# A change to a kernel

A Trainium2 kernel in raw Bass. Each change is traced through the code before it is run; then its result is given, and at the end why.

## The inputs

From the reference program:

~~~python
kernel_name = 'mk_xattn_ffn_d4_seqx_r8_3420c0'
~~~

The reference program's inputs, by name, type and shape:

~~~text
x: float32 [4, 256, 256]
ctx_512: float32 [4, 64, 64]
L0_xattn_Wq: float32 [256, 256]
L0_xattn_Wkv_expand: float32 [512, 64]
L0_xattn_Wout: float32 [256, 256]
L0_ffn_wg: float32 [256, 8]
L0_ffn_W: float32 [8, 256, 256]
L0_ffn_b: float32 [8, 256]
L1_xattn_Wq: float32 [2048, 256]
L1_xattn_w_kc_q: float32 [16, 128, 192]
L1_xattn_w_kc_kv: float32 [16, 128, 64]
L1_xattn_W_qr: float32 [16, 192, 64]
L1_xattn_W_kr: float32 [16, 64, 64]
L1_xattn_Wo: float32 [256, 2048]
L1_ffn_w_gate_up: float32 [2048, 256]
L1_ffn_w_proj: float32 [256, 1024]
L2_xattn_Wq: float32 [2048, 256]
L2_xattn_w_kc_q: float32 [16, 128, 192]
L2_xattn_w_kc_kv: float32 [16, 128, 64]
L2_xattn_W_qr: float32 [16, 192, 64]
L2_xattn_W_kr: float32 [16, 64, 64]
L2_xattn_Wo: float32 [256, 2048]
L2_ffn_router_w: float32 [8, 256]
L2_ffn_gate_up_proj: float32 [8, 256, 1024]
L2_ffn_down_proj: float32 [8, 512, 256]
L2_ffn_shared_gate_w: float32 [256, 512]
L2_ffn_shared_up_w: float32 [256, 512]
L2_ffn_shared_down_w: float32 [512, 256]
L3_xattn_Wq: float32 [2048, 256]
L3_xattn_w_kc_q: float32 [16, 128, 192]
L3_xattn_w_kc_kv: float32 [16, 128, 64]
L3_xattn_W_qr: float32 [16, 192, 64]
L3_xattn_W_kr: float32 [16, 64, 64]
L3_xattn_Wo: float32 [256, 2048]
L3_ffn_gate_w: float32 [64, 256]
L3_ffn_gate_bias: float32 [64]
L3_ffn_w_up_shared: float32 [256, 512]
L3_ffn_w_down_shared: float32 [512, 256]
L3_ffn_w1_experts: float32 [64, 256, 128]
L3_ffn_w2_experts: float32 [64, 128, 256]
~~~

## The kernel

This version passes the check below. Parts that the changes do not touch are left out, as marked.

~~~python
from contextlib import ExitStack
import numpy as np
import concourse.bass as bass
from concourse import mybir
ALU = mybir.AluOpType
ACT = mybir.ActivationFunctionType
F32 = mybir.dt.float32
BF16 = mybir.dt.bfloat16
AX_X = mybir.AxisListType.X
P = 128
NB, SEQ, D = 4, 256, 256
TOK = NB * SEQ
NT = TOK // P
KC = D // P
NH, HL = 16, 64
HP = NH // 2
DC = 64
BANK = 512
EPS = 1e-5
BIG = 3.0e38
MARK = -3.3e38
CREDIT = 2
def done(k):
    return k + 3
# ... lines 25 to 42 left out
class Mem:
# ... lines 44 to 50 left out
    def sb(self, name, shape, dt=F32):
        return self.ctx.enter_context(self.nc.sbuf_tensor(f"{self.tag}_{name}", shape, dt))
    def ps(self, name, shape, dt=F32):
        return self.ctx.enter_context(self.nc.psum_tensor(f"{self.tag}_{name}", shape, dt))
    def sem(self, name):
        return self.sems.new(f"{self.tag}_{name}")
# ... lines 57 to 72 left out
def prepare_context(nc, a, G):
    with Mem(nc, "ctx") as t:
        ctx2 = t.sb("ctx2", [P, 2, DC])
        half = t.sb("half", [P, 2, DC])
        rope = t.sb("rope", [P, 2, DC])
        dup = t.sb("dup", [P, 2, 2, DC])
        ps = t.ps("ps", [P, 2, P])
        ps0 = t.ps("ps0", [P, 2, P])
        loaded, rows_ready, turned, kept = (t.sem(n) for n in ("loaded", "rows", "turned", "kept"))
        with nc.Block() as block:
# ... lines 83 to 95 left out
            def _(dve):
# ... lines 97 to 99 left out
                cos = rope[:, 0:1, :].to_broadcast([P, 2, DC])
                sin = rope[:, 1:2, :].to_broadcast([P, 2, DC])
# ... lines 102 to 125 left out
def fold_layer0(nc, a, G, S, PV):
    with Mem(nc, "fold0") as u:
        wq = u.sb("wq", [P, 2, D])
# ... lines 129 to 133 left out
        ps = u.ps("ps", [P, 4, 2 * NB * HL])
        ps2 = u.ps("ps2", [P, 4, BANK])
        loaded, made, kept, spread, mul, saved = (u.sem(n) for n in ("loaded", "made", "kept", "spread", "mul", "saved"))
        with nc.Block() as block:
# ... lines 138 to 172 left out
            def _(dve):
                dve.wait_ge(loaded, 64)
                for c in range(4):
# ... lines 176 to 180 left out
                    for b in range(NB):
                        k3 = kvT[:, c, b * HL:(b + 1) * HL].unsqueeze(1).to_broadcast([P, 8, HL])
                        ins = nc.vector.tensor_tensor(bd[:, c, b], k3, m3, ALU.mult)
# ... lines 184 to 202 left out
def fold_latent(nc, L, a, G, S, PV):
    C = [0, 512, 768, 896, 1024, 1536]
    with Mem(nc, f"fold{L}") as u:
        wa = u.sb("wa", [P, 2, C[-1]])
        wb = u.sb("wb", [DC, 2, 512])
        krT = u.sb("krT", [P, NB * HL])
        Gw = u.sb("Gw", [P, P])
        MT = u.sb("MT", [P, D])
        Nw = u.sb("Nw", [P, D])
# ... lines 212 to 214 left out
        f_ps = u.ps("f_ps", [P, 2, BANK])
        d_ps = u.ps("d_ps", [P, 2, BANK])
        loaded = [u.sem("loaded0"), u.sem("loaded1")]
        kr_g, n_made, m_made, pv_made, s_made = (u.sem(n) for n in ("kr_g", "n_made", "m_made", "pv_made", "s_made"))
        kr_g_kept, n_kept, m_kept, pv_kept, s0_kept, s1_kept = (
            u.sem(n) for n in ("kr_g_kept", "n_kept", "m_kept", "pv_kept", "s0_kept", "s1_kept"))
        with nc.Block() as block:
# ... lines 222 to 230 left out
            def _(pe):
                for s in (kr_g, n_made, m_made, pv_made, s_made):
                    pe.sem_inc(s, CREDIT)
                with pe.Fori(0, HP // 2) as i:
                    for p in range(2):
                        j = i * 2 + p
                        wq = wa[:, p, C[0]:C[1]].rearrange("k (h i) -> k h i", h=2)
                        kcq = wa[:, p, C[1]:C[2]].rearrange("q (h k) -> q h k", h=2)
                        qr = wa[:, p, C[2]:C[3]].rearrange("q (h r) -> q h r", h=2)
                        kv = wa[:, p, C[3]:C[4]].rearrange("k (h d) -> k h d", h=2)
                        wo = wa[:, p, C[4]:C[5]].rearrange("k (h o) -> k h o", h=2)
                        kcq2 = wb[:, p, 0:256].rearrange("q (h k) -> q h k", h=2)
                        qr2 = wb[:, p, 256:384].rearrange("q (h r) -> q h r", h=2)
                        wkr = wb[:, p, 384:512]
                        pe.wait_ge(loaded[p], (i + 1) * 32)
# ... lines 246 to 257 left out
                        pe.wait_ge(m_kept, done(j - 1))
                        for h in range(2):
                            mm = nc.tensor.matmul(c_ps[64 * h:64 * h + 64, 0:D], Gw[:, 64 * h:64 * h + 64], wq[:, h], start=True, stop=True)
                        mm.then_inc(m_made, 1)
                        pe.wait_ge(n_kept, done(j))
                        pe.wait_ge(pv_kept, done(j - 1))
                        for b in range(NB):
                            mm = nc.tensor.matmul(f_ps[:, b // 2, (b % 2) * D:(b % 2 + 1) * D], G.kbd[:, b, :], Nw[:], start=True, stop=True)
                        mm.then_inc(pv_made, 1)
                        pe.wait_ge(m_kept, done(j))
# ... lines 268 to 274 left out
            def keep_scores(copy, j, h):
                src = d_ps[:, h, :].rearrange("p (c l) -> p c l", l=HL)
                dst = S[:, :, :, bass.ds(j * 2 + h, 1), :].rearrange("p c b h l -> p (c b) (h l)")
                return copy(dst, src)
            @block.scalar
            def _(act):
                for s in (kr_g_kept, m_kept, s0_kept):
                    act.sem_inc(s, CREDIT)
                with act.Fori(0, HP // 2) as i:
                    for p in range(2):
# ... lines 285 to 288 left out
                        nc.scalar.copy(Gw[:], ab_ps[:, 256:384]).then_inc(kr_g_kept, 1)
                        act.wait_ge(m_made, done(j))
                        nc.scalar.copy(MT[:], c_ps[:, 0:D]).then_inc(m_kept, 1)
                        act.wait_ge(s_made, done(j))
                        keep_scores(nc.scalar.copy, j, 0).then_inc(s0_kept, 1)
            @block.vector
            def _(dve):
                for s in (n_kept, pv_kept, s1_kept):
                    dve.sem_inc(s, CREDIT)
                with dve.Fori(0, HP // 2) as i:
                    for p in range(2):
                        j = i * 2 + p
                        dve.wait_ge(n_made, done(j))
                        dve.wait_ge(pv_made, done(j - 1))
                        nc.vector.tensor_copy(Nw[:], e_ps[:, 0:D]).then_inc(n_kept, 1)
                        dve.wait_ge(pv_made, done(j))
                        nc.vector.tensor_copy(PV[:, :, bass.ds(j, 1), :].rearrange("p b j o -> p (b j) o"),
                                              f_ps[:].rearrange("p c (b o) -> p (c b) o", b=2)).then_inc(pv_kept, 1)
                        dve.wait_ge(s_made, done(j))
                        keep_scores(nc.vector.tensor_copy, j, 1).then_inc(s1_kept, 1)
def attend(nc, L, G, S, PV, SC=None, causal=None):
    X = G.X
    with Mem(nc, f"att{L}") as u:
# ... lines 312 to 318 left out
        s_ps = u.ps("s_ps", [P, 2, NH * HL])
# ... lines 320 to 322 left out
        normed, turned, xT_ready, scored, shifted, exped, probs, p_turned, pT_ready, attended, added = (u.sem(n) for n in names)
        stats_ready, inv_ready = u.sem("stats_ready"), u.sem("inv_ready")
        ahead = SC is None
        with nc.Block() as block:
            @block.tensor
            def _(pe):
                for s in (turned, scored, p_turned, attended):
                    pe.sem_inc(s, CREDIT)
# ... lines 331 to 336 left out
                def score(t, p, b):
                    pe.wait_ge(xT_ready, done(t))
                    pe.wait_ge(shifted, done(t - 2))
                    for half in range(2):
                        for c in range(KC):
                            rhs = S[:, c, b, 8 * half:8 * half + 8, :].rearrange("p q h l -> p (q h l)")
                            mm = nc.tensor.matmul(s_ps[:, p, half * BANK:(half + 1) * BANK], xT[:, p, c * P:(c + 1) * P],
                                                  rhs, start=c == 0, stop=c == KC - 1)
                    mm.then_inc(scored, 1)
# ... lines 346 to 368 left out
            def _(dve):
                for s in (normed, shifted, probs, added, stats_ready):
                    dve.sem_inc(s, CREDIT)
# ... lines 372 to 380 left out
                def add(t):
                    xt = X[:, bass.ds(t, 1), :].rearrange("p n d -> p (n d)")
                    dve.wait_ge(attended, done(t))
                    nc.vector.tensor_tensor(xt, xt, o_ps[:, 0:D], ALU.add).then_inc(added, 1)
# ... lines 385 to 389 left out
                def tile(t, p, i, last):
                    if ahead:
                        dve.wait_ge(scored, done(t))
# ... lines 393 to 395 left out
                    if causal is not None and p == 0:
                        sm(nc.vector.tensor_tensor(s, s, causal[:].unsqueeze(1).to_broadcast([P, NH, HL]), ALU.add))
                    sm(nc.vector.tensor_reduce(mx[:, p, :], s, AX_X, ALU.max))
                    dve.wait_ge(p_turned, done(t - 2))
                    nc.vector.tensor_tensor(E[:, p], s, mx[:, p, :].unsqueeze(2).to_broadcast([P, NH, HL]),
# ... lines 401 to 404 left out
                    sm(nc.vector.tensor_reduce(mx[:, p, :], E[:, p], AX_X, ALU.add))
# ... lines 406 to 408 left out
                    nc.vector.tensor_tensor(E[:, p], E[:, p], mx[:, p, :].unsqueeze(2).to_broadcast([P, NH, HL]),
                                            ALU.mult).then_inc(probs, 1)
                    if not isinstance(t, int) or t > 0:
                        add(t - 1)
                pairs(dve, NT, tile)
                add(NT - 1)
                dve.wait_ge(added, done(NT - 1))
            @block.gpsimd
            def _(pool):
                if ahead:
                    link = Chain(pool)
                    pool.sem_inc(inv_ready, CREDIT)
                    def invert(t, p, i, last):
                        pool.wait_ge(stats_ready, done(t))
                        inverse_std(nc, link, small[:, p, :], G.power).then_inc(inv_ready, 1)
                    pairs(pool, NT, invert)
            @block.scalar
            def _(act):
                for s in (xT_ready, exped, pT_ready):
                    act.sem_inc(s, CREDIT)
                def keep_x(t, p):
                    act.wait_ge(turned, done(t))
                    act.wait_ge(scored, done(t - 2))
                    nc.scalar.copy(xT[:, p, :], x_ps[:, 0:D]).then_inc(xT_ready, 1)
                if ahead:
                    keep_x(0, 0)
                    keep_x(1, 1)
                def tile(t, p, i, last):
                    act.wait_ge(shifted, done(t))
                    nc.scalar.activation(E[:, p], E[:, p], ACT.Exp).then_inc(exped, 1)
                    if ahead and last is False:
                        keep_x(t + 2, p)
                    act.wait_ge(p_turned, done(t))
                    act.wait_ge(attended, done(t - 2))
# ... lines 443 to 576 stand in the diff
        w = u.sb("w", [P, CH, BANK])
        ones = u.sb("ones", [P, P], BF16)
        wb = u.sb("wb", [P, 4, BANK], BF16)
        ab = u.sb("ab", [P, 2, BANK], BF16)
        sc = u.sb("sc", [P, 2, BANK], BF16)
        minus_q = u.sb("minus_q", [P, 2, BANK], BF16)
        above = u.sb("above", [P, BANK], BF16)
        below = u.sb("below", [P, BANK], BF16)
        edge = u.sb("edge", [P, BANK])
        step = u.sb("step", [P, 2, BANK], BF16)
        res = u.sb("res", [P, 2, BANK], BF16)
        ps = u.ps("ps", [P, 2, BANK])
        names = ("loaded", "ones_set", "ready", "summed", "marked", "quantised", "widened", "stored")
        loaded, ones_set, ready, summed, marked, quantised, widened, stored = (u.sem(n) for n in names)
        with nc.Block() as block:
            @block.sync
            def _(sp):
                sp.dma_start(w[:, 0:8].rearrange("p (e c) x -> p e c x", e=2), a["L1_gu"].rearrange("e c p k g f -> p e c (k g f)")).then_inc(loaded, 16)
                sp.dma_start(w[:, 8:12].rearrange("p c x -> p (c x)").rearrange("p (e c x) -> p e c x", e=2, c=4),
                             a["L1_down"].rearrange("e c p o -> p e c o")).then_inc(loaded, 16)
                sp.wait_ge(widened, CH)
                sp.dma_start(gu_dst.rearrange("e c p k g f -> p e c (k g f)"), w[:, 0:8].rearrange("p (e c) x -> p e c x", e=2)).then_inc(stored, 16)
                sp.dma_start(down_dst.rearrange("e c p o -> p e c o"),
                             w[:, 8:12].rearrange("p c x -> p (c x)").rearrange("p (e c x) -> p e c x", e=2, c=4)).then_inc(stored, 16)
                sp.wait_ge(stored, 32)
            @block.scalar
            def _(act):
                link = Chain(act)
                def start(n):
                    if n >= 4:
                        act.wait_ge(quantised, n - 3)
                    link(nc.scalar.copy(wb[:, n % 4, :], w[:, n, :]))
                    if n >= 2:
                        act.wait_ge(summed, n - 1)
                    nc.scalar.activation(ab[:, n % 2, :], wb[:, n % 4, :], ACT.Abs).then_inc(ready, 1)
                act.wait_ge(loaded, 32)
                start(0)
                start(1)
                for n in range(CH):
# ... lines 616 to 618 left out
                    nc.scalar.copy(w[:, n, :], res[:, n % 2, :]).then_inc(widened, 1)
# ... lines 620 to 654 left out
def rms_scale(nc, G, squares, inv):
    H1 = 1024
    with Mem(nc, "rms") as u:
        ones = u.sb("ones", [P, 1])
        ps = u.ps("ps", [P, NT])
        ready, summed, scaled, raised = (u.sem(n) for n in ("ready", "summed", "scaled", "raised"))
        with nc.Block() as block:
            @block.vector
            def _(dve):
                nc.vector.memset(ones[:], 1.0).then_inc(ready, 1)
                dve.wait_ge(summed, 1)
                nc.vector.tensor_scalar(inv[:], ps[:], 1.0 / H1, float(np.finfo(np.float32).eps), ALU.mult, ALU.add).then_inc(scaled, 1)
# ... lines 667 to 673 left out
            def _(pool):
                pool.wait_ge(scaled, 1)
                nc.gpsimd.tensor_tensor(inv[:], inv[:], G.power[:, 0:1].to_broadcast([P, NT]), ALU.pow).then_inc(raised, 1)
                pool.wait_ge(raised, 1)
def normalise_all(nc, tag, G, XT, xn=None):
    with Mem(nc, tag) as u:
        small = u.sb("small", [P, NT, 9])
        xn = xn or u.sb("xn", [P, NT, D])
        ps = u.ps("ps", [P, NT, BANK])
        stats_ready, inv_ready, normed, turned, kept = (u.sem(n) for n in ("stats", "inv", "normed", "turned", "kept"))
        with nc.Block() as block:
            @block.vector
            def _(dve):
# ... lines 687 to 689 left out
                for t in range(NT):
                    ins = nc.vector.bn_aggr(small[:, t, 6:8], small[:, t, 0:6])
                ins.then_inc(stats_ready, 1)
# ... lines 693 to 696 left out
            def _(pool):
# ... lines 698 to 701 left out
                nc.gpsimd.tensor_tensor(inv, inv, G.power[:, 0:1].to_broadcast([P, NT]), ALU.pow).then_inc(inv_ready, 1)
# ... lines 703 to 710 left out
            def _(act):
                for t in range(NT):
                    act.wait_ge(turned, t + 1)
                    nc.scalar.copy(XT[:, :, t * P:(t + 1) * P], ps[:, t, 0:D].rearrange("p (c x) -> p c x", c=KC)).then_inc(kept, 1)
                act.wait_ge(kept, NT)
def route(nc, tag, G, XT, w, E, kind, chosen, sel):
    GR, GS = 8, E // 8
    k = 6 if kind == "group" else 1
    with Mem(nc, tag) as u:
# ... lines 720 to 730 left out
        ps_bank = u.ps("ps", [P, BANK])
        ps = ps_bank[:, 0:NT * E].rearrange("p (t e) -> p t e", t=NT)
        logits, shifted, exped = (u.sem(n) for n in ("logits", "shifted", "exped"))
        def bc(ap, n):
            return ap.unsqueeze(2).to_broadcast([P, NT, n])
        def choose(link, padded, n, replaced, tops, mask):
            for t in range(NT):
                ins = nc.vector.max(tops[:, t, :], padded[:, t, :])
            link(ins)
            for t in range(NT):
                ins = nc.vector.match_replace(replaced[:, t, :], tops[:, t, :], padded[:, t, :], MARK)
            link(ins)
            link(nc.vector.tensor_scalar(mask, replaced[:, :, 0:n], MARK, None, ALU.is_equal))
        with nc.Block() as block:
# ... lines 745 to 755 left out
            def _(dve):
# ... lines 757 to 765 left out
                else:
                    nc.vector.tensor_scalar(val[:], lg[:], -1.0, None, ALU.mult).then_inc(shifted, 1)
# ... lines 768 to 775 left out
                if kind == "group":
                    link(nc.vector.tensor_tensor(lg[:], val[:], G.bias[:].unsqueeze(1).to_broadcast([P, NT, E]), ALU.add))
                    for t in range(NT):
                        for g in range(GR):
                            ins = nc.vector.max(gtop[:, t, g, :], lg[:, t, g * GS:(g + 1) * GS])
# ... lines 781 to 797 left out
def add_transposed(nc, tag, G, o_ps, scale_of=None):
# ... lines 799 to 828 left out
def dispatch(nc, tag, G, E, K, NTL, chosen, comb, slot, weight, expert_row):
    with Mem(nc, tag) as u:
# ... lines 831 to 841 left out
        st_ps = u.ps("st", [P, BANK])
# ... lines 843 to 847 left out
        with nc.Block() as block:
# ... lines 849 to 863 left out
            def _(dve):
# ... lines 865 to 882 left out
                for t in range(NT):
                    ins = nc.vector.max(top[:, t, :], at[:, t, :])
# ... lines 885 to 929 left out
def expert_tiles(nc, L, kind, G, E, NTL, xs, ys, wa, wb, expert_row):
    F = {"linear": 0, "relu2": P, "glu": 4 * P}[kind]
    FC = F // P
# ... lines 933 to 935 left out
    with Mem(nc, f"tiles{L}") as u:
# ... lines 937 to 949 left out
        loaded = [u.sem(f"loaded{s}") for s in range(4)]
# ... lines 951 to 971 left out
        with nc.Block() as block:
# ... lines 973 to 985 left out
            def _(pe):
# ... lines 987 to 991 left out
                def load_experts(i):
                    if isinstance(i, int):
                        lo, hi = max(0, i - 3), min(NTL, i + 3)
                        src = expert_row[0:1, lo:hi]
                    else:
                        lo, hi = 0, 6
# ... lines 998 to 1091 left out
def glu_experts(nc, L, E, G, XT, gu_dram, down_dram, o_ps, squares=None, beside=None):
    FC = 4
    with Mem(nc, f"glu{L}") as u:
# ... lines 1095 to 1103 left out
        loaded = [u.sem(f"loaded{c}") for c in range(FC)]
        with nc.Block() as block:
# ... lines 1106 to 1168 left out
            def _(dve):
# ... lines 1170 to 1174 left out
                def expert(e, last):
                    for q in range(8):
# ... lines 1177 to 1180 left out
                        if squares is not None:
                            dve.wait_ge(squared, done(s))
                            half = squares[:, h * BANK:(h + 1) * BANK]
# ... lines 1184 to 1188 left out
def relu2_experts(nc, E, G, XT, w1_dram, w2_dram, o_ps, beside=None):
    SL = 4
    with Mem(nc, "moe") as u:
# ... lines 1192 to 1197 left out
        loaded = [u.sem(f"loaded{s}") for s in range(SL)]
        with nc.Block() as block:
# ... lines 1200 to 1202 left out
            def _(sp):
                with sp.Fori(0, E // SL) as i:
                    for p in range(SL):
                        e = i * SL + p
                        sp.wait_ge(folded, e + 1)
                        sp.dma_start(w1[:, p], w1_dram[bass.ds(e, 1)].rearrange("e p c f -> p (e c) f")).then_inc(loaded[p], 16)
                        sp.dma_start(w2[:, p], w2_dram[bass.ds(e, 1)].rearrange("e p o -> p (e o)")).then_inc(loaded[p], 16)
            @block.tensor
            def _(pe):
                pe.sem_inc(hidden, CREDIT)
                pe.sem_inc(folded, SL)
# ... lines 1214 to 1218 left out
                def make(e, s, n):
                    pe.wait_ge(loaded[s], n)
# ... lines 1221 to 1247 left out
            def _(act):
                act.sem_inc(relued, CREDIT)
# ... lines 1250 to 1256 left out
            def _(dve):
                nc.vector.memset(zero[:], 0.0).then_inc(zeroed, 1)
                dve.sem_inc(acted, CREDIT)
                with dve.Fori(0, E // SL) as i:
                    for s in range(SL):
                        e, p = i * SL + s, s % 2
                        dve.wait_ge(relued, done(e))
                        nc.vector.tensor_tensor(r[:, p, :], r[:, p, :], r[:, p, :], ALU.mult).then_inc(acted, 1)
def program(nc, a, out):
    sems = Mem.sems = Semaphores(nc)
    G = Mem(nc, "g")
    with G:
        G.ident = G.sb("ident", [P, P])
        G.power = G.sb("power", [P, 2])
        G.X = G.sb("X", [P, NT, D])
        G.ctxT = G.sb("ctxT", [DC, NB * HL])
        G.kT = G.sb("kT", [P, NB * HL])
        G.kbd = G.sb("kbd", [P, NB, 2 * HL])
        G.tri = G.sb("tri", [P, P])
        G.iota = G.sb("iota", [P, 1])
        G.router = {L: G.sb(f"router{L}", [P, KC, E]) for L, E in ((0, 8), (2, 8), (3, 64))}
        G.bias = G.sb("bias", [P, 64])
        prepare_context(nc, a, G)
        with Mem(nc, "L0a") as m:
            S = m.sb("S", [P, KC, NB, NH, HL])
            PV = m.sb("PV", [P, NB, HP, D])
            causal = m.sb("causal", [P, HL])
            cl = m.sem("cl")
# ... lines 1285 to 1288 left out
        G.scattered = G.ctx.enter_context(nc.semaphore("scattered"))
        G.got = [G.ctx.enter_context(nc.semaphore(f"got{t}")) for t in range(NT)]
        G.scatters = G.gathers = 0
        xs = {L: nc.dram_tensor(f"xs{L}", (n * P, D), F32, kind="Internal").ap() for L, n in ((0, 16), (2, 16), (3, 112))}
        ys = {L: nc.dram_tensor(f"ys{L}", (n * P, D), F32, kind="Internal").ap() for L, n in ((0, 16), (2, 16), (3, 112))}
        zeros = G.sb("zeros", [P, D])
        zeroed = G.sem("zeroed")
        cleared = {L: G.ctx.enter_context(nc.semaphore(f"cleared{L}")) for L in xs}
        nc.vector.memset(zeros[:], 0.0).then_inc(zeroed, 1)
        nc.sync.wait_ge(zeroed, 1)
        for L, n in ((0, 16), (2, 16), (3, 112)):
            for c in range(0, n, 16):
                nc.sync.dma_start(xs[L][c * P:(c + 16) * P, :].rearrange("(n p) d -> p n d", p=P),
                                  zeros[:].unsqueeze(1).to_broadcast([P, 16, D])).then_inc(cleared[L], 16)
        def routed(L, E, K, NTL, kind, wa_shape, wa_dram, wb_shape, wb_dram, shared):
            with Mem(nc, f"f{L}") as m:
# ... lines 1305 to 1307 left out
                with Mem(nc, f"g{L}") as w:
                    wa = w.sb("wa", wa_shape)
                    wb = w.sb("wb", wb_shape)
                    w_loaded, scaled = w.sem("w_loaded"), w.sem("scaled")
                    with Mem(nc, f"h{L}") as n:
                        XT = n.sb("XT", [P, KC, TOK])
# ... lines 1314 to 1323 left out
                        def scatter(pool):
                            pool.wait_ge(cleared[L], NTL)
                            if L == 2:
                                for t in range(NT):
                                    nc.gpsimd.tensor_scalar(xn[:, t, :], xn[:, t, :], weight[:, t:t + 1], None, ALU.mult).then_inc(scaled, 1)
# ... lines 1329 to 1350 left out
        with Mem(nc, "L1a") as m:
            SC = m.sb("SC", [P, NT, NH, HL])
            PV = m.sb("PV", [P, NB, HP, D])
            with Mem(nc, "L1x") as x:
                XT = x.sb("XT", [P, KC, TOK])
# ... lines 1356 to 1361 left out
        with Mem(nc, "L1f") as m:
            XT = m.sb("XT", [P, KC, TOK])
# ... lines 1364 to 1371 left out
        for L in (2, 3):
            sems.recycle()
            with Mem(nc, f"L{L}a") as m:
                S = m.sb("S", [P, KC, NB, NH, HL])
                PV = m.sb("PV", [P, NB, HP, D])
                fold_latent(nc, L, a, G, S, PV)
                attend(nc, L, G, S, PV)
# ... lines 1379 to 1383 left out
        written = G.sem("written")
        nc.sync.dma_start(out.rearrange("(n p) d -> p n d", p=P), G.X[:]).then_inc(written, 16)
        nc.sync.wait_ge(written, 16)
def rope_tables(length, dim):
    inv = (1.0 / 10000.0 ** (np.arange(0, dim, 2, dtype=np.float32) / np.float32(dim))).astype(np.float32)
    f = np.arange(length, dtype=np.float32)[:, None] * inv[None, :]
    return np.repeat(np.sin(f), 2, axis=-1).astype(np.float32), np.repeat(np.cos(f), 2, axis=-1).astype(np.float32)
def lay_out(inp):
    a = {"x": inp["x"].reshape(TOK, D), "ctx_512": inp["ctx_512"].reshape(NB * HL, DC)}
    a["c_ident"] = np.eye(P, dtype=np.float32)
    sin, cos = rope_tables(HL, DC)
    sign = np.concatenate([-np.ones(DC // 2), np.ones(DC // 2)]).astype(np.float32)
    a["c_rope_k"] = np.stack([np.concatenate([cos, cos]), np.concatenate([sin * sign, sin * sign])])
    a["c_head_mask"] = (np.arange(P)[:, None] // 16 == np.arange(8)[None]).astype(np.float32)
    a["c_causal"] = np.where(np.arange(HL)[None] <= np.arange(P)[:, None], 0.0, -1e30).astype(np.float32)
    a["L0_wkvT"] = inp["L0_xattn_Wkv_expand"].T
    a["L0_xattn_Wq"] = inp["L0_xattn_Wq"]
    a["L0_woutT"] = inp["L0_xattn_Wout"].T
    a["L0_ffn_wg"] = inp["L0_ffn_wg"]
    a["L0_w"] = inp["L0_ffn_W"].reshape(8, D, KC, P).transpose(3, 0, 2, 1).reshape(P, -1)
    a["L0_b"] = inp["L0_ffn_b"].reshape(1, -1)
    a["c_tri"] = np.triu(np.ones((P, P), np.float32), 1)
    a["c_iota"] = np.arange(P, dtype=np.float32)[:, None]
    def pair(x, rows):
        r, h, c = x.shape
        return x.reshape(r, HP, 2, c).transpose(1, 0, 2, 3).reshape(HP, rows, 2 * c)
    for L in (1, 2, 3):
        w = {k: inp[f"L{L}_xattn_{k}"] for k in ("Wq", "w_kc_q", "w_kc_kv", "W_qr", "W_kr", "Wo")}
        wq = pair(w["Wq"].reshape(NH, P, D).transpose(1, 0, 2), P)
        kcq = w["w_kc_q"].transpose(2, 0, 1)
        qr = w["W_qr"].transpose(1, 0, 2)
        kv = pair(w["w_kc_kv"].transpose(1, 0, 2), P)
# ... lines 1416 to 1435 stand in the diff
        return w.reshape(e, KC, P, 2, f // P, P).transpose(0, 4, 2, 1, 3, 5)
    wg = inp["L1_ffn_w_gate_up"].reshape(2, 2, 512, D).transpose(0, 1, 3, 2)
    a["L1_gu"] = gate_up(wg[0], wg[1])
    a["L1_down"] = inp["L1_ffn_w_proj"].T.reshape(2, 4, P, D)
    a["L2_router"] = inp["L2_ffn_router_w"].T
    g2 = inp["L2_ffn_gate_up_proj"]
    a["L2_gu"] = g2.reshape(8, KC, P, 1024).transpose(2, 0, 1, 3).reshape(P, -1)
    a["L2_down"] = inp["L2_ffn_down_proj"].reshape(8, 4, P, D).transpose(2, 0, 1, 3).reshape(P, -1)
    a["L2_gu_shared"] = gate_up(inp["L2_ffn_shared_gate_w"][None], inp["L2_ffn_shared_up_w"][None])
    a["L2_down_shared"] = inp["L2_ffn_shared_down_w"].reshape(1, 4, P, D)
    a["L3_router"] = inp["L3_ffn_gate_w"].T
    a["L3_ffn_gate_bias"] = inp["L3_ffn_gate_bias"]
    a["L3_w1"] = inp["L3_ffn_w1_experts"].reshape(64, KC, P, P).transpose(2, 0, 1, 3).reshape(P, -1)
    a["L3_w2"] = inp["L3_ffn_w2_experts"].transpose(1, 0, 2).reshape(P, -1)
    a["L3_w1_shared"] = inp["L3_ffn_w_up_shared"].reshape(KC, P, 4, P).transpose(2, 1, 0, 3)
    a["L3_w2_shared"] = inp["L3_ffn_w_down_shared"].reshape(4, P, D)
    return a
def kernel(**inputs):
    import concourse.bacc as bacc
    from concourse.bass_utils import run_bass_kernel_spmd
    nc = bacc.Bacc("TRN2", target_bir_lowering=False, num_devices=1)
    arrays, aps = {}, {}
    for name, value in lay_out({k: np.asarray(v) for k, v in inputs.items()}).items():
        value = np.ascontiguousarray(value)
        arrays[f"in_{name}"] = value
        aps[name] = nc.dram_tensor(f"in_{name}", value.shape, mybir.dt.from_np(value.dtype), kind="ExternalInput").ap()
    out = nc.dram_tensor("out_0", (TOK, D), F32, kind="ExternalOutput").ap()
    program(nc, aps, out)
    r = run_bass_kernel_spmd(nc, [arrays], core_ids=[0])
    return r.results[0]["out_0"].reshape(NB, SEQ, D)
~~~

## The check

Each version is built for the chip and then run in the instruction-level simulator with its race detector on. The run must end, and the outputs must be finite and agree with the reference within bounds. A version can fail by a data race, a semaphore race, a deadlock, NaN or inf, wrong values, a read of memory that it has not written, or a refusal by the build. The simulator fills memory that was never written with NaN and refuses most reads of bytes that still belong to an earlier tile. The race detector takes semaphore waits and drains, with what follows from them, as order. Queue order serves between TensorE's matmuls and transposes, except in the row-tile case below; on another engine it does not order a compute instruction's write after an earlier compute instruction's read, whatever the distance. It also counts as data races, when nothing orders them, two engines on one PSUM bank and 32-partition quadrant, reads included; two matmuls from different row tiles of one tiling mode into one bank and quadrant; and two Pool instructions in which different Q7 cores both read or both write the same 16 partitions, the cores being counted from each operand's start partition. A wait on an engine's compute instruction covers its earlier compute instructions. Most reads of SBUF or PSUM bytes last written under another tensor's name are refused, padding included.

## Change 1, to the kernel above

~~~diff
--- before.py
+++ after.py
@@ -443,134 +443,162 @@
                     nc.scalar.copy(pT[:, p], p_ps[:]).then_inc(pT_ready, 1)
                 pairs(act, NT, tile)
 def roped_scores(nc, a, G, XT, SC, PV):
-    C = [0, 512, 1024, 1152, 1664, 2048]
+    CW = [0, 1024, 1792, 2048, 3072, 3840]
+    GROUPS, STEPS, PIECES = 4, 6, 11
     with Mem(nc, "fold1") as u:
-        wa = u.sb("wa", [P, 2, C[-1]])
-        wb = u.sb("wb", [DC, 2, P])
-        tab = u.sb("tab", [P, 3, SEQ])
-        krT = u.sb("krT", [P, NB * HL])
-        Nw = u.sb("Nw", [P, D])
-        W2 = u.sb("W2", [P, 2, 3, NB * HL])
-        M = u.sb("M", [P, 2, KC, 2, P])
-        y = u.sb("y", [P, 3, TOK])
-        kn_ps = u.ps("kn_ps", [P, BANK])
-        m_ps = u.ps("m_ps", [P, KC, D])
-        w_ps = u.ps("w_ps", [P, 4, NB * HL])
-        q_ps = u.ps("q_ps", [P, 2, BANK])
-        s_ps = u.ps("s_ps", [P, NT, HL])
-        f_ps = u.ps("f_ps", [P, 2, D])
+        wa = u.sb("wa", [P, 2, CW[-1]])
+        wb = u.sb("wb", [DC, 2, 3 * P])
+        tab = u.sb("tab", [P, 3, 4, SEQ])
+        krT = u.sb("krT", [P, 3, NB * HL])
+        Nw = u.sb("Nw", [P, 2, D])
+        W2 = u.sb("W2", [P, 2, 3, 2, NB, 2, HL])
+        M = u.sb("M", [P, 2, KC, 2, 4 * 96])
+        y = u.sb("y", [P, 2, 2, BANK])
+        part = u.sb("part", [P, 2, 2, BANK])
+        aux = u.ps("aux", [P, 2, BANK])
+        q_ps = u.ps("q_ps", [P, 2, 2, BANK])
+        s_ps = u.ps("s_ps", [P, 4, 4 * HL])
         tab_loaded = u.sem("tab_loaded")
         loaded = [u.sem("loaded0"), u.sem("loaded1")]
-        names = ("kn_made", "m_made", "w_made", "qb_made", "pv_made", "scored", "kn_kept", "m_kept", "w_kept", "roped", "pv_kept", "sc_kept")
-        kn_made, m_made, w_made, qb_made, pv_made, scored, kn_kept, m_kept, w_kept, roped, pv_kept, sc_kept = (u.sem(n) for n in names)
+        names = ("piece_made", "piece_kept", "q_made", "q_read", "roped", "scored", "sc_kept")
+        piece_made, piece_kept, q_made, q_read, roped, scored, sc_kept = (u.sem(n) for n in names)
         with nc.Block() as block:
             @block.sync
             def _(sp):
-                sp.dma_start(tab[:], a["c_rope_q"]).then_inc(tab_loaded, 16)
-                with sp.Fori(0, HP // 2) as i:
-                    for p in range(2):
-                        j = i * 2 + p
-                        sp.wait_ge(scored, j * 4 + 5)
-                        sp.dma_start(wa[:, p, :], a["L1_wa"][bass.ds(j, 1)].rearrange("j p c -> p (j c)")).then_inc(loaded[p], 16)
-                        sp.dma_start(wb[:, p, :], a["L1_wb"][bass.ds(j, 1)].rearrange("j p c -> p (j c)")).then_inc(loaded[p], 16)
+                for g in range(GROUPS):
+                    if g >= 2:
+                        sp.wait_ge(piece_made, (g - 1) * PIECES)
+                    sp.dma_start(wa[:, g % 2, :], a["L1_wa"][g]).then_inc(loaded[g % 2], 16)
+                    sp.dma_start(wb[:, g % 2, :], a["L1_wb"][g]).then_inc(loaded[g % 2], 16)
+                    if g == 0:
+                        sp.dma_start(tab[:], a["c_rope_q"]).then_inc(tab_loaded, 16)
             @block.tensor
             def _(pe):
-                pe.sem_inc(pv_made, 4)
-                pe.sem_inc(scored, 9)
-                for s in (kn_made, m_made, w_made):
-                    pe.sem_inc(s, CREDIT)
-                pe.sem_inc(qb_made, 8)
-                with pe.Fori(0, HP // 2) as i:
-                    for p in range(2):
-                        j = i * 2 + p
-                        wq = wa[:, p, C[0]:C[1]].rearrange("k (h i) -> k h i", h=2)
-                        kcq = wa[:, p, C[1]:C[2]].rearrange("k (h q) -> k h q", h=2)
-                        kv = wa[:, p, C[2]:C[3]].rearrange("k (h d) -> k h d", h=2)
-                        wo = wa[:, p, C[3]:C[4]].rearrange("k (h o) -> k h o", h=2)
-                        qrT = wa[:, p, C[4]:C[5]].rearrange("r (s q) -> r s q", s=3)
-                        pe.wait_ge(loaded[p], (i + 1) * 32)
-                        pe.wait_ge(kn_kept, done(j - 1))
-                        nc.tensor.matmul(kn_ps[:, 0:256], wb[:, p, :], G.kT[0:DC, :], start=True, stop=True)
-                        for h in range(2):
-                            mm = nc.tensor.matmul(kn_ps[64 * h:64 * h + 64, 256:512], kv[:, h], wo[:, h], start=True, stop=True)
-                        mm.then_inc(kn_made, 1)
-                        for r in range(2):
-                            h = j * 2 + r
-                            pe.wait_ge(m_kept, done(h - 1))
-                            for ic in range(KC):
-                                mm = nc.tensor.matmul(m_ps[:, ic, :], wq[:, r, ic * P:(ic + 1) * P], kcq[:, r], start=True, stop=True)
-                            mm.then_inc(m_made, 1)
-                            pe.wait_ge(kn_kept, done(j))
-                            pe.wait_ge(w_kept, done(h - 1))
-                            for s in range(3):
-                                mm = nc.tensor.matmul(w_ps[:, s, :], qrT[64 * r:64 * r + 64, s, :], krT[64 * r:64 * r + 64, :], start=True, stop=True)
-                            mm.then_inc(w_made, 1)
-                            pe.wait_ge(pv_kept, done(j * 2 + r - 1))
-                            for b in range(2):
-                                mm = nc.tensor.matmul(f_ps[:, b, :], G.kbd[:, 2 * r + b, :], Nw[:], start=True, stop=True)
-                            mm.then_inc(pv_made, 1)
-                            pe.wait_ge(m_kept, done(h))
-                            for n in range(4):
-                                half, qc = n // 2, n % 2
-                                k = h * 4 + n
-                                pe.wait_ge(roped, done(k - 2))
-                                for ic in range(KC):
-                                    mm = nc.tensor.matmul(q_ps[:, qc, :], M[:, r, ic, qc, :], XT[:, ic, half * BANK:(half + 1) * BANK],
-                                                          start=ic == 0, stop=ic == KC - 1)
-                                mm.then_inc(qb_made, 1)
-                            pe.wait_ge(w_kept, done(h))
-                            pe.wait_ge(sc_kept, done(h - 1))
-                            for half in range(2):
-                                pe.wait_ge(roped, done(h * 4 + 2 * half + 1))
-                                for t in range(4 * half, 4 * half + 4):
-                                    b = t // 2
-                                    for s in range(3):
-                                        mm = nc.tensor.matmul(s_ps[:, t, :], y[:, s, t * P:(t + 1) * P], W2[:, r, s, b * HL:(b + 1) * HL],
-                                                              start=s == 0, stop=s == 2)
-                                mm.then_inc(scored, 1)
+                def piece(g, i):
+                    p, n = g % 2, g * PIECES + i
+                    wq = wa[:, p, CW[0]:CW[1]].rearrange("k (h i) -> k h i", h=4)
+                    kcq = wa[:, p, CW[1]:CW[2]].rearrange("k (h q) -> k h q", h=4)
+                    kv = wa[:, p, CW[2]:CW[3]].rearrange("k (h d) -> k h d", h=4)
+                    wo = wa[:, p, CW[3]:CW[4]].rearrange("k (h o) -> k h o", h=4)
+                    qr = wa[:, p, CW[4]:CW[5]].rearrange("r (c u x) -> r c u x", c=3, u=2)
+                    wkr = wb[:, p, :].rearrange("d (c r) -> d c r", c=3)
+                    if i == 0:
+                        pe.wait_ge(loaded[p], (g // 2 + 1) * 32)
+                    if n > 0:
+                        pe.wait_ge(piece_kept, n)
+                    if i < 4:
+                        for ic in range(KC):
+                            mm = nc.tensor.matmul(aux[:, 0, ic * 192:(ic + 1) * 192], wq[:, i, ic * P:(ic + 1) * P], kcq[:, i],
+                                                  start=True, stop=True)
+                    elif i == 4:
+                        for c in range(2):
+                            mm = nc.tensor.matmul(aux[:, 0, c * 256:(c + 1) * 256], wkr[:, c], G.kT[0:DC, :], start=True, stop=True)
+                    elif i == 5:
+                        nc.tensor.matmul(aux[:, 0, 0:256], wkr[:, 2], G.kT[0:DC, :], start=True, stop=True)
+                        for h in range(4):
+                            half = 64 * (h % 2)
+                            mm = nc.tensor.matmul(aux[half:half + 64, 1, (h // 2) * D:(h // 2 + 1) * D], kv[:, h], wo[:, h], start=True, stop=True)
+                    elif i < 9:
+                        c = i - 6
+                        for x in range(2):
+                            for e in range(2):
+                                mm = nc.tensor.matmul(aux[:, e, x * 256:(x + 1) * 256], qr[64 * e:64 * e + 64, c, x], krT[64 * e:64 * e + 64, c, :],
+                                                      start=True, stop=True)
+                    else:
+                        for b in range(NB):
+                            mm = nc.tensor.matmul(aux[:, b // 2, (b % 2) * D:(b % 2 + 1) * D], G.kbd[:, b, :], Nw[:, i - 9],
+                                                  start=True, stop=True)
+                    mm.then_inc(piece_made, 1)
+                def project(g, st, x):
+                    n = g * STEPS + st
+                    half, c = st // 3, st % 3
+                    if x == 0 and n >= 2:
+                        pe.wait_ge(q_read, n - 1)
+                    for ic in range(KC):
+                        mm = nc.tensor.matmul(q_ps[:, n % 2, x, :], M[:, g % 2, ic, x, c * P:(c + 1) * P],
+                                              XT[:, ic, half * BANK:(half + 1) * BANK], start=ic == 0, stop=ic == KC - 1)
+                    if x:
+                        mm.then_inc(q_made, 1)
+                def score(g, st):
+                    n = g * STEPS + st
+                    half, c = st // 3, st % 3
+                    pe.wait_ge(roped, n + 1)
+                    if c == 0 and n >= 3:
+                        pe.wait_ge(sc_kept, n // 3)
+                    for t in range(4):
+                        for x in range(2):
+                            mm = nc.tensor.matmul(s_ps[:, t, c * HL:(c + 2) * HL], y[:, n % 2, x, t * P:(t + 1) * P],
+                                                  W2[:, g % 2, c, x, 2 * half + t // 2].rearrange("p e l -> p (e l)"),
+                                                  start=c == 0 and x == 0 and t % 2 == 0, stop=c == 2 and x == 1, skip_group_check=True)
+                    mm.then_inc(scored, 1)
+                for i in range(PIECES):
+                    piece(0, i)
+                for g in range(GROUPS):
+                    for st in range(STEPS):
+                        project(g, st, 0)
+                        if g + 1 < GROUPS:
+                            piece(g + 1, 2 * st)
+                        project(g, st, 1)
+                        if g + 1 < GROUPS and 2 * st + 1 < PIECES:
+                            piece(g + 1, 2 * st + 1)
+                        n = g * STEPS + st
+                        if n:
+                            score((n - 1) // STEPS, (n - 1) % STEPS)
+                score(GROUPS - 1, STEPS - 1)
             @block.scalar
             def _(act):
-                for s in (kn_kept, m_kept, w_kept, sc_kept, pv_kept):
-                    act.sem_inc(s, CREDIT)
-                with act.Fori(0, HP // 2) as i:
-                    for p in range(2):
-                        j = i * 2 + p
-                        act.wait_ge(kn_made, done(j))
-                        act.wait_ge(w_made, done(j * 2 - 1))
-                        act.wait_ge(pv_made, j * 2 + 4)
-                        nc.scalar.copy(krT[:], kn_ps[:, 0:256])
-                        nc.scalar.copy(Nw[:], kn_ps[:, 256:512]).then_inc(kn_kept, 1)
-                        for r in range(2):
-                            h = j * 2 + r
-                            act.wait_ge(m_made, done(h))
-                            act.wait_ge(qb_made, h * 4 + 4)
-                            nc.scalar.copy(M[:, r].rearrange("p i q x -> p i (q x)"), m_ps[:]).then_inc(m_kept, 1)
-                            act.wait_ge(w_made, done(h))
-                            act.wait_ge(scored, h * 2 + 7)
-                            nc.scalar.copy(W2[:, r], w_ps[:, 0:3]).then_inc(w_kept, 1)
-                            act.wait_ge(pv_made, j * 2 + r + 5)
-                            nc.scalar.copy(PV[:, 2 * r:2 * r + 2, bass.ds(j, 1), :].rearrange("p b j o -> p (b j) o"), f_ps[:]).then_inc(pv_kept, 1)
-                            act.wait_ge(scored, h * 2 + 11)
-                            nc.scalar.copy(SC[:, :, bass.ds(h, 1), :].rearrange("p t h l -> p (t h) l"), s_ps[:]).then_inc(sc_kept, 1)
+                def keep_piece(g, i):
+                    p = g % 2
+                    act.wait_ge(piece_made, g * PIECES + i + 1)
+                    if i < 4:
+                        ins = nc.scalar.copy(M[:, p, :, :, i * 96:(i + 1) * 96],
+                                             aux[:, 0, 0:384].rearrange("p (k u x) -> p k u x", k=KC, u=2))
+                    elif i == 4:
+                        ins = nc.scalar.copy(krT[:, 0:2, :], aux[:, 0, :].rearrange("p (c l) -> p c l", c=2))
+                    elif i == 5:
+                        nc.scalar.copy(krT[:, 2, :], aux[:, 0, 0:256])
+                        ins = nc.scalar.copy(Nw[:], aux[:, 1, :].rearrange("p (j o) -> p j o", j=2))
+                    elif i < 9:
+                        c = i - 6
+                        for x in range(2):
+                            ins = nc.scalar.copy(W2[:, p, c, x].rearrange("p b e l -> p e b l"),
+                                                 aux[:, :, x * 256:(x + 1) * 256].rearrange("p e (b l) -> p e b l", b=NB))
+                    else:
+                        ins = nc.scalar.copy(PV[:, :, 2 * g + i - 9, :], aux[:].rearrange("p c (b o) -> p (c b) o", b=2))
+                    ins.then_inc(piece_kept, 1)
+                def keep_scores(n):
+                    g, half = n // 2, n % 2
+                    act.wait_ge(scored, 3 * n + 3)
+                    nc.scalar.copy(SC[:, 4 * half:4 * half + 4, 4 * g:4 * g + 4, :].rearrange("p t h l -> p t (h l)"), s_ps[:]).then_inc(sc_kept, 1)
+                for i in range(PIECES):
+                    keep_piece(0, i)
+                for g in range(GROUPS):
+                    for st in range(STEPS):
+                        if g + 1 < GROUPS:
+                            keep_piece(g + 1, 2 * st)
+                            if 2 * st + 1 < PIECES:
+                                keep_piece(g + 1, 2 * st + 1)
+                        n = g * STEPS + st
+                        if n and n % 3 == 0:
+                            keep_scores(n // 3 - 1)
+                keep_scores(2 * GROUPS - 1)
             @block.vector
             def _(dve):
-                dve.sem_inc(roped, CREDIT)
                 dve.wait_ge(tab_loaded, 16)
-                with dve.Fori(0, HP // 2) as i:
-                    for p in range(2):
-                        for r in range(2):
-                            h = i * 4 + p * 2 + r
-                            for n in range(4):
-                                half, qc = n // 2, n % 2
-                                k = h * 4 + n
-                                dve.wait_ge(qb_made, k + 9)
-                                if qc == 0:
-                                    dve.wait_ge(scored, h * 2 + 8 + half)
-                                for s in ((0, 1) if qc == 0 else (2,)):
-                                    v = q_ps[:, qc, :].rearrange("p (b t) -> p b t", b=2)
-                                    ins = nc.vector.tensor_tensor(y[:, s, half * BANK:(half + 1) * BANK].rearrange("p (b t) -> p b t", b=2),
-                                                                  v, tab[:, s:s + 1, :].to_broadcast([P, 2, SEQ]), ALU.mult)
-                                ins.then_inc(roped, 1)
+                for n in range(GROUPS * STEPS):
+                    c, p = n % 3, n % 2
+                    def rotate(dst, x, k):
+                        return nc.vector.tensor_tensor(dst.rearrange("p (b t) -> p b t", b=2), q_ps[:, p, x, :].rearrange("p (b t) -> p b t", b=2),
+                                                       tab[:, c, k:k + 1, :].to_broadcast([P, 2, SEQ]), ALU.mult)
+                    dve.wait_ge(q_made, n + 1)
+                    if n >= 2:
+                        dve.wait_ge(scored, n - 1)
+                    rotate(y[:, p, 0], 0, 0)
+                    rotate(part[:, p, 0], 1, 1)
+                    rotate(y[:, p, 1], 1, 2)
+                    rotate(part[:, p, 1], 0, 3).then_inc(q_read, 1)
+                    dve.wait_ge(q_read, n + 1)
+                    nc.vector.tensor_tensor(y[:, p], y[:, p], part[:, p], ALU.add).then_inc(roped, 1)
 def quantise(nc, a, gu_dst, down_dst):
     CH = 12
     with Mem(nc, "quant") as u:
@@ -1416,20 +1444,29 @@
         wo = pair(w["Wo"].reshape(D, NH, P).transpose(2, 1, 0), P)
         kr = pair(w["W_kr"].transpose(1, 0, 2), DC)
         if L == 1:
-            rot = (np.arange(192) + 96) % 192
-            qn = w["w_kc_q"].transpose(1, 0, 2)
-            qrT = w["W_qr"].transpose(0, 2, 1)
-            order = np.concatenate([np.arange(P), rot[:P], np.arange(P, 192), rot[P:]])
-            qrT = qrT[:, :, order].reshape(HP, P, 384)
-            kcqn = pair(qn[:, :, np.concatenate([np.arange(192), np.arange(P, 192)])], P)
-            a["L1_wa"] = np.concatenate([wq, kcqn, kv, wo, qrT], axis=2)
-            a["L1_wb"] = kr
+            def four(x):
+                return x.reshape(4, 4, *x.shape[1:])
+            wq1 = four(w["Wq"].reshape(NH, P, D)).transpose(0, 2, 1, 3).reshape(4, P, -1)
+            kcq1 = four(w["w_kc_q"]).transpose(0, 2, 1, 3).reshape(4, P, -1)
+            kv1 = four(w["w_kc_kv"]).transpose(0, 2, 1, 3).reshape(4, P, -1)
+            wo1 = four(w["Wo"].reshape(D, NH, P).transpose(1, 2, 0)).transpose(0, 2, 1, 3).reshape(4, P, -1)
+            qr1 = np.zeros((4, 2, DC, 3, 2, P), np.float32)
+            for g in range(4):
+                for c in range(3):
+                    for e in range(2):
+                        h = c + e
+                        lo, hi = max(96 * h, P * c), min(96 * h + 96, P * c + P)
+                        for half in range(2):
+                            qr1[g, e, :, c, half, lo - P * c:hi - P * c] = w["W_qr"][4 * g + h, 96 * half + lo - 96 * h:96 * half + hi - 96 * h].T
+            a["L1_wa"] = np.concatenate([wq1, kcq1, kv1, wo1, qr1.reshape(4, P, -1)], axis=2)
+            kr1 = four(w["W_kr"])
+            a["L1_wb"] = np.concatenate([kr1[:, h] for h in (0, 1, 1, 2, 2, 3)], axis=2)
             continue
         a[f"L{L}_wa"] = np.concatenate([wq, pair(kcq[:P], P), pair(qr[:P], P), kv, wo], axis=2)
         a[f"L{L}_wb"] = np.concatenate([pair(kcq[P:], DC), pair(qr[P:], DC), kr], axis=2)
     sin, cos = (x.T for x in rope_tables(SEQ, 192))
-    sinp = np.concatenate([sin[96:], -sin[:96]])
-    a["c_rope_q"] = np.stack([cos[:P], sinp[:P], np.concatenate([cos[P:], sinp[P:]])], axis=1)
+    packed = np.arange(4 * 96).reshape(3, P) % 96
+    a["c_rope_q"] = np.stack([cos[packed], -sin[packed], cos[packed + 96], sin[packed + 96]], axis=2).transpose(1, 0, 2, 3)
     def gate_up(gate, up):
         w = np.stack([gate, up], axis=2)
         e, _, _, f = w.shape
~~~

### Trace

1. Hunks in order.
- `CW`, `GROUPS, STEPS, PIECES = 4, 6, 11`: the work goes from eight head pairs to four groups of four heads.
- SBUF shapes of `wa, wb, tab, krT, Nw, W2, M, y` change and `part` is new. PSUM becomes `aux` (2 banks), `q_ps` (4), `s_ps` (2). Twelve semaphores become seven, plus the load ones.
- SP: static double-buffered loads. PE: `piece`, `project`, `score`. ACT: `keep_piece`, `keep_scores`. DVE: four multiplies and one add per step.
- Host: new `L1_wa`, `L1_wb`, `c_rope_q`.

2. Space. PSUM is 2+4+2 = 8 banks; `s_ps` is 4·256·4 = 4096 bytes, so t=0,1 lie in one bank and t=2,3 in the next. The old set was 1+1+2+2+1+1 = 8 as well. SBUF per partition is 30720+3072+12288+3072+2048+24576+12288+8192+8192 = 104448 bytes. `SC`, `PV` and `XT` add 73728, and the printed `G` tensors about 15.3 KB. The sum is near 193.5 KB against roughly 213 KB usable, so the margin is about 19 KB. The caller's lines 1356 to 1361 are left out.

3. Host layout. `wq1` is (4,128,1024), `kcq1` (4,128,768), `kv1` (4,128,256), `wo1` (4,128,1024), `qr1` 3·2·128 = 768. The ends 1024, 1792, 2048, 3072, 3840 match `CW`. `L1_wb` is (4,64,384) with heads (0,1),(1,2),(2,3), so chunk c holds heads c and c+1.
Do the slices of `qr1` cover every packed row? c=0: head 0 rows 0-95, head 1 rows 96-127. c=1: head 1 rows 128-191, head 2 rows 192-255. c=2: head 2 rows 256-287, head 3 rows 288-383. Complete, and the rest stays zero, so the other head in a chunk contributes nothing.

4. Rope signs. The old tables give rotated_i = q_i·cos_i − q_{i+96}·sin_i, and rotated_{i+96} = q_{i+96}·cos_{i+96} + q_i·sin_{i+96}. The new `tab` holds cos, −sin, cos(+96), sin(+96). `rotate(y[:, p, 0], 0, 0)` with `rotate(part[:, p, 0], 1, 1)` gives the first; `(y.., 1, 2)` with `(part.., 0, 3)` the second. The stack is (3,128,4,256), transposed to (128,3,4,256), which is `tab`'s shape. Each multiply has one PSUM input, which VectorE allows.

5. Pieces, shapes. i<4: output is 2·192 = 384 columns in bank 0, copied to `M[:, p, :, :, i*96:(i+1)*96]` as [P,2,2,96] on both sides. i=4 fills 512 columns, i=5 256 in bank 0 plus four 64-partition blocks filling bank 1. For h=2 the block sits at half 0, columns 256-511, pair 1, and `PV[:, :, 2 * g + i - 9, :]` takes pair 2g+1 at i=10. i=6..8: rows are packed q rows, columns (b l), bank e is head c+e; the copy's views are both [P,2,4,64].

6. Row tiles. At i=6, `qr[64 * e:64 * e + 64, c, x]` uses row tiles 0 and 64. Do they meet in one bank? The output is `aux[:, e, ...]`, so tile 0 always hits bank 0 and tile 64 bank 1. The earlier piece's tile-0 matmul into `aux` is separated by `pe.wait_ge(piece_kept, n)`, which follows ACT's wait on `piece_made`. No shared bank.

7. Piece handshake. n=1 waits `piece_kept` 1, raised after ACT waited `piece_made` 1; so PE writes and ACT reads of `aux` alternate strictly. Piece (0,6) reads `krT` after kept 6, which includes i=5; piece 9 reads `Nw` after kept 9. `krT` is overwritten at (1,4) only after `piece_made` 16, later than its readers (0,6)-(0,8). `Nw` at (1,5) is later than (0,10). First `project(0,0,0)` follows a wait for kept 10, which covers `M` and also `W2` from pieces 6-8.

8. `M` and `W2` reuse. ACT writes `M[:, 0]` for g=2 after `piece_made` 23, issued after `project(1,0,0)`, so after every project of g=0; matmuls complete in program order, as the Trainium skill's TensorE page states. `W2[:, 0]` is rewritten at (2,6), in iteration n=9; its last reader, `score(0,5)`, was issued in iteration 6, before piece (2,2). Ordered.

9. Loads. g=2 waits `piece_made` 11, the end of group 0's pieces, before refilling slot 0; g=3 waits 22. `loaded[0]` needs 32 then 64, and the second pair is issued only after PE passed 32. The full increment is awaited, so no partial count of two in-flight uses is mixed.

10. q slots. `project` at n=2 waits `q_read` 1, the last read of step 0. At n=23 it waits 22, step 21's reads. DVE at n waits `q_made` n+1, attached to the x=1 matmul. PE and DVE never sit on one slot together.
Is `part` safe? Its writer at n=2 follows the add at n=0 on DVE, where queue order does not serve. The add raises `roped` 1, `score` 0 waits it and raises `scored` 1, and DVE waits `scored, n - 1` = 1. That chain also covers `y`. The add's own inputs are covered by `dve.wait_ge(q_read, n + 1)`.

11. Accumulation in `s_ps`. Does t=1, lacking `start`, add onto old data? The t=0, x=0 matmul at c=0 clears the bits of the whole 2 KiB bank, and t=1 then overwrites; the Trainium skill's PSUM page gives this idiom for disjoint columns. c=0 writes columns 0-127, c=1 64-191, c=2 128-255. Columns 64-127 accumulate from c=0 and c=1, 128-191 are overwritten at c=1 and added to at c=2, 192-255 are overwritten at c=2. No later start falls inside the half. Bank 1 has its own start at t=2. Correct.

12. `sc_kept`: `score` step 3 waits 1; step 21 waits 7. ACT at n=3 keeps pieces (1,6),(1,7), then waits `scored` 3, which PE issues in iteration 3 after those pieces. PE iteration 4: piece (1,8) needs only (1,7), already kept; piece (1,9) needs (1,8), kept after `keep_scores(0)`; then `score` 3 finds 1. At n=21 `scored` 21 comes from iteration 21; the final keep waits 24. No cycle. The copy target [P,4,256] equals `s_ps`.

13. Token mapping: `half` covers 512 tokens, two batches; `2 * half + t // 2` is the batch of tile 4·half+t, and each `tab` row of 256 repeats over both batches. `XT` columns match.

14. Block end: the last `SC` copy is not waited on inside. The printed `fold_latent` ends its `S` writes alike, and the removed loop too; the exit's code is not printed. `skip_group_check=True` is a builder argument whose handling the Trainium skill does not describe; the arithmetic of step 11 does not depend on it.

15. Weighing: no fault found. The riskiest access is the unstarted accumulation in `s_ps`, closed by `start=c == 0 and x == 0 and t % 2 == 0` together with `pe.wait_ge(sc_kept, n // 3)`. Residual risk is space in unseen lines and the group check. The forecast is a pass.

Verdict before the run: it passes the check (chance of passing: 87 in 100).

### Result

The version passed the check. It also gave the right result on a Trainium2 chip.

## Why change 1 passed

A near version deadlocked:

~~~text
DeadlockException: Deadlock detected!
simulate(): machine quiescent with 62 timeline(s) still parked — deadlock:
  core 0 I-2069: parked on SemWait { wait: SyncWait { sync_type: semaphore, id: 181, ant_name: Some("fold1_piece_made"), wait_mode: sem_ge_imm, wait_value: Some(12), wait_reg: None }, receive_overhead_ns: 0 }
  core 0 I-2127: parked on SemWait { wait: SyncWait { sync_type: semaphore, id: 182, ant_name: Some("fold1_piece_kept"), wait_mode: sem_ge_imm, wait_value: Some(12), wait_reg: None }, receive_overhead_ns: 29 }
[cut]
~~~

From that version to this one:

~~~diff
--- before.py
+++ after.py
@@ -445,5 +445,5 @@
 def roped_scores(nc, a, G, XT, SC, PV):
     CW = [0, 1024, 1792, 2048, 3072, 3840]
-    GROUPS, STEPS, PIECES = 4, 6, 12
+    GROUPS, STEPS, PIECES = 4, 6, 11
     with Mem(nc, "fold1") as u:
         wa = u.sb("wa", [P, 2, CW[-1]])
@@ -505,10 +505,8 @@
                                 mm = nc.tensor.matmul(aux[:, e, x * 256:(x + 1) * 256], qr[64 * e:64 * e + 64, c, x], krT[64 * e:64 * e + 64, c, :],
                                                       start=True, stop=True)
-                    elif i < 11:
+                    else:
                         for b in range(NB):
                             mm = nc.tensor.matmul(aux[:, b // 2, (b % 2) * D:(b % 2 + 1) * D], G.kbd[:, b, :], Nw[:, i - 9],
                                                   start=True, stop=True)
-                    else:
-                        return
                     mm.then_inc(piece_made, 1)
                 def project(g, st, x):
@@ -542,5 +540,5 @@
                             piece(g + 1, 2 * st)
                         project(g, st, 1)
-                        if g + 1 < GROUPS:
+                        if g + 1 < GROUPS and 2 * st + 1 < PIECES:
                             piece(g + 1, 2 * st + 1)
                         n = g * STEPS + st
@@ -552,6 +550,4 @@
                 def keep_piece(g, i):
                     p = g % 2
-                    if i == 11:
-                        return
                     act.wait_ge(piece_made, g * PIECES + i + 1)
                     if i < 4:
@@ -581,5 +577,6 @@
                         if g + 1 < GROUPS:
                             keep_piece(g + 1, 2 * st)
-                            keep_piece(g + 1, 2 * st + 1)
+                            if 2 * st + 1 < PIECES:
+                                keep_piece(g + 1, 2 * st + 1)
                         n = g * STEPS + st
                         if n and n % 3 == 0:
~~~

The easiest place to break is the group boundary of the piece count. Thresholds are computed as `n = g * PIECES + i`, while the semaphores count increments, so each number needs one increment.

Here `PIECES` is 11. Every piece 0 to 10 ends in `mm.then_inc(piece_made, 1)` and `ins.then_inc(piece_kept, 1)`. Six steps offer twelve places, and `2 * st + 1 < PIECES` drops the twelfth on both PE and ACT. Piece (1,0) therefore has n = 11 and waits for kept 11, which is reached; ACT waits for made 12, which that piece raises.

The near version had `PIECES` 12, with piece 11 returning before its increment on both engines. Both semaphores stop at 11. PE at (1,0) waits `piece_kept` 12, the wait of I-2127. SP at g=2 waits `(g - 1) * PIECES` = 12 on `piece_made`, very likely I-2069. ACT would wait for made 13; that line is not in the printed part of the message. No further increment can come.

The rule, that a threshold must count only increments really made, comes from the code; the message shows the two values.

The trace in hindsight. The forecast was right. Steps 7, 9 and 12 carry it: kept 1, made 16, made 11 and 22, and no cycle around `sc_kept`; all recount correctly. Step 7 did not walk the boundary from (0,10) to (1,0), and no step tested the guard `2 * st + 1 < PIECES`, where the near version failed. The pass settles the space doubt of step 2, which rested on lines 1356 to 1361, and for this kernel the group check of step 14. Step 14's unseen block exit caused no failure in the check or in the chip run.

To carry over. When a loop is replaced by numbered pieces interleaved over a fixed number of places, check at the first group boundary that every number used in a wait has a matching increment, and that surplus places are skipped on both engines without taking a number.
